# A change to a kernel

A Trainium2 kernel in raw Bass. Each change is traced through the code before it is run; then its result is given, and at the end why.

## The inputs

From the reference program:

~~~python
kernel_name = 'mk_cond_resid_d4_seqx_r4_45e015'
~~~

The reference program's inputs, by name, type and shape:

~~~text
x: float32 [2, 1024, 256]
cond_1024: float32 [2, 256]
L0_cond_W_q: float32 [256, 256]
L0_cond_b_q: float32 [256]
L0_cond_W_kv: float32 [256, 512]
L0_cond_b_kv: float32 [512]
L0_cond_no_op_k: float32 [1, 16, 1, 16]
L0_cond_no_op_v: float32 [1, 16, 1, 16]
L0_cond_W_proj: float32 [256, 256]
L0_cond_b_proj: float32 [256]
L1_cond_router_w: float32 [8, 256]
L1_cond_router_t_w: float32 [8, 256]
L1_cond_router_bias: float32 [8]
L1_cond_sw1: float32 [512, 256]
L1_cond_sw3: float32 [512, 256]
L1_cond_sw2: float32 [256, 512]
L1_cond_rw1: float32 [8, 128, 256]
L1_cond_rw2: float32 [8, 256, 128]
L2_cond_weight_matrix: float32 [512, 256]
L2_cond_W_proj: float32 [256, 256]
L2_cond_b_proj: float32 [256]
L3_cond_Wx: float32 [256, 1024]
L3_cond_Wh: float32 [256, 1024]
L3_cond_b: float32 [1024]
~~~

## The kernel

This version passes the check below. Parts that the changes do not touch are left out, as marked.

~~~python
from contextlib import ExitStack
import concourse.bass as bass
from concourse import mybir
F32 = mybir.dt.float32
ALU = mybir.AluOpType
ACT = mybir.ActivationFunctionType
AX = mybir.AxisListType
PE_ENGINE = mybir.EngineType.PE
P = 128
B, T, D = 2, 1024, 256
C = D // P
HEADS = 16
HS = 512
E = 8
G4 = 4 * D
TOP_K = 2
EPS = 1e-9
U = 8
NB = U * B
BATCHES = T // U
LEAD = 3
READY = 2 * U
J = 4
HC = D // J
GI, GF, GO, GC = 0, 1, 2, 3
UNITS = 3
KS = P // 32
BLOCKS = UNITS * KS
FOLD = (0, 1, 2, 3, 4)
FOLD_1, FOLD_2 = 3, 7
SMALL = {}
def _pack_small():
    at = 0
    for name, width in (("cond", C * B), ("b_q", C), ("b_kv", 2 * C), ("no_k", C), ("no_v", C),
                        ("b_proj2", C), ("router", C * E), ("router_t", C * E), ("router_bias", E),
                        ("head", C * HEADS), ("before", E * E), ("ident", P), ("own", NB), ("pick", P),
                        ("sum_tiles", NB), ("mine", 2 * E), ("b_proj", D)):
        SMALL[name] = (at, at + width)
        at += width
    return at
N_SMALL = _pack_small()
def cond_stack_kernel(nc, x, small, wkv, wq, wproj, up, we, down, wproj2, wu, wx, wh, bias_z, y):
    ctx = ExitStack()
    with ctx:
        def sb(name, shape):
            return ctx.enter_context(nc.sbuf_tensor(name, shape, F32))
        def sem(name):
            return ctx.enter_context(nc.semaphore(name))
# ... lines 49 to 52 left out
        up_sb = sb("up_sb", [P, C, J, 4 * P])
        we_sb = sb("we_sb", [P, C, D])
# ... lines 55 to 60 left out
        def part(name, pattern=None, **kw):
            ap = small_sb[:, SMALL[name][0]:SMALL[name][1]]
            return ap.rearrange(pattern, **kw) if pattern else ap
# ... lines 64 to 72 left out
        before = part("before", "p (e f) -> p e f", e=E)
# ... lines 74 to 86 left out
        value_w = sb("value_w", [P, D])
# ... lines 88 to 91 left out
        down_e = sb("down_e", [P, BLOCKS, D])
# ... lines 93 to 97 left out
        x1_first = sb("x1_first", [P, C, J, 32])
        fall_both = sb("fall_both", [P, 2, E])
        w1 = sb("w1", [B * HEADS, NB])
        w1_own = sb("w1_own", [P, NB])
        x1 = sb("x1", [P, C, J, 32])
# ... lines 103 to 126 left out
        half_act = sb("half_act", [P, P])
# ... lines 128 to 131 left out
        hid_t = sb("hid_t", [P, BLOCKS * 32])
# ... lines 133 to 136 left out
        WIN = 2 * U
        h_ring = sb("h_ring", [P, U, C, WIN])
        NCELL = C * B
# ... lines 140 to 143 left out
        BANK = 512
        psum = ctx.enter_context(nc.psum_tensor("psum", [P, 8 * BANK], F32))
        bank = [psum[:, n * BANK:(n + 1) * BANK] for n in range(8)]
# ... lines 147 to 150 left out
        T_I, Z_C = 3 * BANK + HC, 4 * BANK
# ... lines 152 to 154 left out
        def by_row(ap):
            return ap.rearrange("p (c r) -> p c r", r=32)
# ... lines 157 to 161 left out
        cell_c = cell_all.rearrange("p (q k) -> p q k", k=4)[:, :, 3]
        units = bank[5]
        scores_b = bank[5][0:B * HEADS, 0:NB]
        route_b = bank[5][:, 32:32 + E]
        partial_b = bank[7][:, 0:D]
        x3_b = bank[7][:, D:D + C * NB].rearrange("p (c t) -> p c t", c=C)
        attn_b = bank[7][:, D + C * NB:D + 2 * C * NB].rearrange("p (c t) -> p c t", c=C)
        scores_first_b = bank[6][0:B * HEADS, 64:64 + LEAD * NB]
        attn_first_b = bank[6][:, 128:128 + 2 * C * NB].rearrange("p (c n t) -> p c n t", c=C, n=2)
# ... lines 171 to 198 left out
        xa_in = sem("xa_in")
        x_ready = sem("x_ready")
        first_scores = sem("first_scores")
        first_w1 = sem("first_w1")
        w1_out = sem("w1_out")
        own_first = sem("own_first")
        own_out = sem("own_out")
        attn_made = sem("attn_made")
        x1_out = sem("x1_out")
# ... lines 208 to 210 left out
        ratio_out = sem("ratio_out")
        s_in = sem("s_in")
        s_out = sem("s_out")
        inv_in = sem("inv_in")
        inv_out = sem("inv_out")
        stream_made = sem("stream_made")
        gate_step = sem("gate_step")
        gates_out = sem("gates_out")
        up_made = sem("up_made")
        gelu_out = sem("gelu_out")
        hid_a_out = sem("hid_a_out")
        hid_s_out = sem("hid_s_out")
        hid_e_out = sem("hid_e_out")
        hid_st = sem("hid_st")
        hid_e0t = sem("hid_e0t")
        hid_e1t = sem("hid_e1t")
        down_made = sem("down_made")
        partial_out = sem("partial_out")
        x3_made = sem("x3_made")
        x3_out = sem("x3_out")
        moved = sem("moved")
        bias_scaled = sem("bias_scaled")
        x_bias = sem("x_bias")
        f_based = sem("f_based")
        i_based = sem("i_based")
        x_injected = sem("x_injected")
# ... lines 237 to 253 left out
        def _(sp):
            sp.dma_start(small_sb[:, :], small).then_inc(small_in, 16)
            sp.dma_start(wkv_sb[:], wkv).then_inc(w_in["wkv"], 16)
            sp.dma_start(wq_sb[:], wq).then_inc(w_in["wq"], 16)
            sp.dma_start(x_first[:].rearrange("p n c t -> p n (c t)"),
                         x[0:LEAD].rearrange("n p k -> p n k")).then_inc(w_in["x_first"], 16)
            for name, dst, src in (("wproj", wproj_sb, wproj), ("we", we_sb, we), ("down", down_sb, down),
                                   ("up", up_sb, up), ("wproj2", wproj2_sb, wproj2), ("wu", wu_sb, wu)):
                sp.dma_start(dst[:], src).then_inc(w_in[name], 16)
            sp.dma_start(bias_sb[:], bias_z).then_inc(w_in["bias_z"], 16)
            sp.dma_start(wx_sb[:], wx).then_inc(w_in["wx"], 16)
            sp.dma_start(wh_sb[:], wh).then_inc(w_in["wh"], 16)
            def load_a(n):
                sp.dma_start(x_a[:].rearrange("p c t -> p (c t)"), n).then_inc(xa_in, 16)
            def load_s(n):
                sp.dma_start(x_s[:].rearrange("p c t -> p (c t)"), n).then_inc(xs_in, 16)
            load_a(x[LEAD - 1])
            load_s(x[LEAD])
            sp.wait_ge(xa_in, 16)
            sp.wait_ge(xs_in, 16)
            sp.sem_inc(x_ready, READY + U)
            with sp.Fori(0, BATCHES) as i:
                sp.wait_ge(x1_out, i * U + (READY + U))
                load_a(x[bass.ds(i + LEAD, 1), :, :].rearrange("n p k -> p (n k)"))
                sp.wait_ge(route_made, i * U + (READY + U))
                load_s(x[bass.ds(i + (LEAD + 1), 1), :, :].rearrange("n p k -> p (n k)"))
                sp.wait_ge(xa_in, i * 16 + 32)
                sp.wait_ge(xs_in, i * 16 + 32)
                sp.sem_inc(x_ready, U)
                sp.wait_ge(y_made, i * U + U)
                sp.dma_start(y[bass.ds(i, 1), :, :].rearrange("n p k -> p (n k)"),
                             y_sb[:].rearrange("p c t -> p (c t)")).then_inc(y_stored, 16)
            sp.wait_ge(y_stored, 16 * (BATCHES + 1))
        @block.gpsimd
        def _(pool):
# ... lines 289 to 295 left out
            pool.sem_inc(h_read, READY + U)
            pool.memset(w1_own[:, :], 0.0).then_inc(cleared, 1)
            pool.memset(value_w[:, :], 0.0).then_inc(cleared, 1)
            pool.memset(own_both[:, :], 0.0).then_inc(cleared, 1)
            pool.memset(x1_first[:], 0.0).then_inc(cleared, 1)
            pool.memset(x1[:], 0.0).then_inc(cleared, 1)
            pool.memset(route_t[:, :], 0.0).then_inc(cleared, 1)
            pool.memset(h_ring[:, :, :, :], 0.0).then_inc(cleared, 1)
            pool.memset(one[:, :], 1.0).then_inc(cleared, 1)
            pool.memset(half[:, :], 0.5).then_inc(cleared, 1)
            pool.wait_ge(cleared, 9)
            pool.memset(w1_own[32:33, :], 1.0).then_inc(cleared, 1)
            pool.memset(own_both[32:33, :], 1.0).then_inc(cleared, 1)
            pool.wait_ge(cleared, 11)
            def add_eight(terms, out, at):
                pool.wait_ge(gate_step, at)
                pool.tensor_tensor(terms[:, :, 0:4], terms[:, :, 0:4], terms[:, :, 4:8], ALU.add).then_inc(gate_step, 1)
                pool.wait_ge(gate_step, at + 1)
                pool.tensor_tensor(terms[:, :, 0:2], terms[:, :, 0:2], terms[:, :, 2:4], ALU.add).then_inc(gate_step, 1)
                pool.wait_ge(gate_step, at + 2)
                pool.tensor_tensor(out, terms[:, :, 0:1], terms[:, :, 1:2], ALU.add).then_inc(gate_step, 1)
            def gates(count, u_tanh):
                rivals = sel[:, :].unsqueeze(1).to_broadcast([P, E, E])
                own_sel = sel[:, :].unsqueeze(2).to_broadcast([P, E, E])
                pool.sem_clear(gate_step)
                pool.wait_ge(fall_out, count)
                pool.tensor_tensor(num[:, :], one[:, :], u_tanh, ALU.add)
                pool.tensor_tensor(rest[:, :], one[:, :], u_tanh, ALU.subtract).then_inc(ratio_in, U)
                pool.wait_ge(ratio_out, count)
                pool.tensor_tensor(num[:, :], num[:, :], ratio[:, :], ALU.mult).then_inc(gate_step, 1)
                for k in range(4):
# ... lines 327 to 329 left out
                pool.tensor_tensor(rest[:, :], num[:, :], one[:, :], ALU.add).then_inc(s_in, U)
                pool.wait_ge(s_out, count)
                pool.tensor_tensor(sel[:, :], s_all[:, :], router_bias, ALU.add).then_inc(gate_step, 1)
                pool.wait_ge(gate_step, 6)
# ... lines 334 to 357 left out
                pool.tensor_tensor(comb_b[:, :], top[:, :], bad[:, :].to_broadcast([P, E]),
                                   ALU.mult).then_inc(gate_step, 1)
                pool.wait_ge(inv_out, count)
                pool.tensor_tensor(comb[:, :], s_top[:, :], inv[:, :].to_broadcast([P, E]),
                                   ALU.mult).then_inc(gate_step, 1)
# ... lines 363 to 368 left out
                pool.wait_ge(gate_step, 30)
            def weigh(count):
                pool.wait_ge(gelu_out, count)
                return pool.tensor_tensor(hid_e[:, :].rearrange("p (e n) -> p e n", e=2), gelu_act[:, :, :],
                                          gate_w[:, :].unsqueeze(2).to_broadcast([P, 2, P]), ALU.mult)
            def move():
                return pool.tensor_copy(x3[:, :, 0:NB], x3[:, :, NB:2 * NB])
            gates(U, fall_both[:, 0, :])
            weigh(U).then_inc(hid_e_out, U)
# ... lines 378 to 391 left out
                pool.tensor_tensor(y_sb[:, :, :], x3[:, :, 0:NB], half_h[:, :, :], ALU.add).then_inc(y_made, U)
                pool.wait_ge(y_made, i * U + U)
                move().then_inc(moved, U)
        @block.scalar
        def _(act):
            act.preload_act_table_set("gelu_and_others")
            def fall_tanh(count):
                act.wait_ge(route_made, count)
                nc.scalar.activation(fall[:, :], route_b, ACT.Tanh, scale=-1.0 / 32).then_inc(fall_out, U)
            def unit_acts(count):
                act.wait_ge(up_made, count)
                nc.scalar.activation(half_act[:, :], units[:, 0:P], ACT.Tanh, scale=0.5)
                nc.scalar.activation(gelu_act[:, :, :].rearrange("p e n -> p (e n)"), units[:, 2 * P:4 * P],
                                     ACT.Gelu).then_inc(gelu_out, U)
            def take_partial(count, up_to):
                act.wait_ge(down_made, count)
                nc.scalar.activation(partial[:, :], partial_b, ACT.Copy).then_inc(partial_out, up_to)
            act.wait_ge(first_scores, 1)
            act.wait_ge(score_out, 2)
            nc.scalar.activation(w1_first[:, :], scores_first_b, ACT.Tanh, bias=score_b[:, 0:1],
                                 scale=0.5).then_inc(first_w1, 1)
            act.wait_ge(route_made, READY)
            nc.scalar.activation(fall_both[:, :, :], route_first_b, ACT.Tanh, scale=-1.0 / 32).then_inc(fall_out, READY)
            def take_fold(k):
                act.wait_ge(fold_made, k + 1)
                nc.scalar.activation(down_e[:, k, :], bank[FOLD[k % len(FOLD)]][:, 0:D], ACT.Copy,
                                     scale=(0.5 if k < KS else 1.0) / (1 + TOP_K)).then_inc(fold_out, 1)
            for k in range(FOLD_1):
                take_fold(k)
            unit_acts(U)
            act.wait_ge(u_in_out, 1)
            nc.scalar.activation(u_act[:, :, :], u_in[:, :, :], ACT.Gelu).then_inc(u_out, 1)
            for k in range(FOLD_1, BLOCKS):
                take_fold(k)
            act.wait_ge(hid_e_out, U)
            unit_acts(2 * U)
            take_partial(READY, READY)
            with act.Fori(READY, READY + T, U) as t:
                for u in range(U):
                    now = act.snap(t + (u + 1))
                    step = slice(u * B, (u + 1) * B)
                    act.wait_ge(f_turned, now)
                    nc.scalar.activation(f_act[:, :].rearrange("p (c b) -> p c b", b=B),
                                         by_row(t_f)[:, :, step], ACT.Tanh).then_inc(a_f, 1)
                    act.wait_ge(i_and_c_in, act.snap(t * 2 + (2 * u + 2)))
                    nc.scalar.activation(i_and_c_out.rearrange("p g (c b) -> p g c b", b=B),
                                         i_and_c[:, :, :, step], ACT.Tanh).then_inc(terms_in, 1)
                    act.wait_ge(o_made, now)
                    nc.scalar.activation(o_act[:, :].rearrange("p (c b) -> p c b", b=B),
                                         by_row(z_o)[:, :, step], ACT.Tanh)
                    act.wait_ge(cell, now)
                    nc.scalar.activation(c_tanh, cell_c, ACT.Tanh).then_inc(cell_tanh, 1)
                    if u == 2:
                        take_partial(now, U)
                    elif u == 1:
                        fall_tanh(now)
                        nc.scalar.activation(w1[:, :], scores_b, ACT.Tanh, bias=score_b[:, 0:1],
                                             scale=0.5).then_inc(w1_out, U)
                    elif u == 5:
                        unit_acts(now)
        @block.vector
        def _(dve):
            def pairs(ap):
                return ap.unsqueeze(2).to_broadcast([P, C, B])
            nc.vector.memset(partial_b, 0.0).then_inc(bank_clear, 1)
            nc.vector.memset(cell_all, 0.0).then_inc(bank_clear, 1)
            nc.vector.memset(addend[:, :], 1.0).then_inc(terms_set, 1)
            nc.vector.memset(o_act[:, :], 0.0).then_inc(terms_set, 1)
            dve.wait_ge(cleared, 11)
# ... lines 461 to 468 left out
            dve.wait_ge(diff_made, 2)
            for dst, src in ((k_heads, k_diff), (v_heads, v_diff)):
                for m in range(C):
                    nc.vector.tensor_tensor(dst[:, m, :, :],
                                            head[:, m, :].unsqueeze(1).to_broadcast([P, B, HEADS]),
                                            src[:, m, :].unsqueeze(2).to_broadcast([P, B, HEADS]),
                                            ALU.mult).then_inc(heads_made, 1)
            dve.wait_ge(score_made, 1)
            nc.vector.tensor_copy(score_w[:, :, :].rearrange("p c r -> p (c r)"),
                                  bank[1][:, 0:C * B * HEADS]).then_inc(score_out, 1)
            nc.vector.tensor_scalar(score_b[:, :], bank[2][0:B * HEADS, 0:1], 0.5, None,
                                    ALU.mult).then_inc(score_out, 1)
            def mask(src, done, up_to):
                nc.vector.scalar_tensor_tensor(out=w1_own[0:B * HEADS, :], in0=src, scalar=1.0, in1=own,
                                               op0=ALU.add, op1=ALU.mult).then_inc(done, up_to)
            def invert_ratio(count):
                dve.wait_ge(ratio_in, count)
                nc.vector.reciprocal(ratio[:, :], rest[:, :]).then_inc(ratio_out, U)
            def invert_s(count):
                dve.wait_ge(s_in, count)
                nc.vector.reciprocal(s_all[:, :], rest[:, :]).then_inc(s_out, U)
            def invert_inv(count):
                dve.wait_ge(inv_in, count)
                nc.vector.reciprocal(inv[:, :], den_eps[:, :]).then_inc(inv_out, U)
            def attended(dst, attn, src):
                nc.vector.tensor_tensor(dst[:, :, :, 0:NB], attn.unsqueeze(2).to_broadcast([P, C, J, NB]),
                                        src.unsqueeze(2).to_broadcast([P, C, J, NB]), ALU.add).then_inc(x1_out, U)
            def hidden_a(count):
                dve.wait_ge(gelu_out, count)
                nc.vector.scalar_tensor_tensor(out=hid_a[:, :], in0=half_act[:, :], scalar=1.0, in1=units[:, 0:P],
                                               op0=ALU.add, op1=ALU.mult).then_inc(hid_a_out, U)
            def hidden_s(count):
                dve.wait_ge(hid_a_out, count)
                nc.vector.tensor_tensor(hid_s[:, :], hid_a[:, :], units[:, P:2 * P], ALU.mult).then_inc(hid_s_out, U)
            def turn(unit, src, done, up_to):
                nc.vector.transpose(hid_t[:, unit * P:(unit + 1) * P], src).then_inc(done, up_to)
            def layer3(up_to):
                nc.vector.tensor_tensor(x3[:, :, NB:2 * NB].rearrange("p c (u b) -> p c u b", b=B),
                                        x3_b.rearrange("p c (u b) -> p c u b", b=B),
                                        cond_t[:, :, :].unsqueeze(2).to_broadcast([P, C, U, B]),
                                        ALU.add).then_inc(x3_out, up_to)
            def bias_x(up_to):
                nc.vector.tensor_copy(z_x, bias_sb[:, :, :]).then_inc(x_bias, up_to)
            def base_f(up_to):
                nc.vector.tensor_copy(z_f, z_x[:, GF, :]).then_inc(f_based, up_to)
            dve.wait_ge(w_in["we"], 16)
            for c in range(C):
                at = we_sb[:, c, c * P:(c + 1) * P]
                nc.vector.tensor_tensor(at, at, ident, ALU.add).then_inc(we_ident, 1)
            dve.wait_ge(value_made, 1)
            nc.vector.tensor_copy(value_w[0:B * HEADS, :], bank[3][0:B * HEADS, 0:D]).then_inc(value_out, 1)
            nc.vector.tensor_tensor(value_w[B * HEADS:B * HEADS + 1, :], bank[3][B * HEADS:B * HEADS + 1, 0:D],
                                    b_proj, ALU.add).then_inc(value_out, 1)
            dve.wait_ge(first_w1, 1)
# ... lines 523 to 526 left out
            mask(w1_first[:, 2 * NB:3 * NB], own_first, 1)
            dve.wait_ge(value_made, 2)
            nc.vector.tensor_copy(route_t[0:B, :], route_t_b).then_inc(value_out, 1)
            dve.wait_ge(w_in["x_first"], 16)
            dve.wait_ge(attn_made, 1)
            attended(x1_first, attn_first_b[:, :, 0, :], x_first[:, 0, :, :])
            attended(x1, attn_first_b[:, :, 1, :], x_first[:, 1, :, :])
            invert_ratio(U)
            invert_s(U)
            hidden_a(U)
            hidden_s(U)
            dve.wait_ge(hid_s_out, U)
            turn(0, hid_s[:, :], hid_st, READY)
            dve.wait_ge(u_made, 1)
            nc.vector.tensor_tensor(u_in[:, :, :], u_b, pairs(b_proj2), ALU.add).then_inc(u_in_out, 1)
            dve.wait_ge(w_in["bias_z"], 16)
            nc.vector.tensor_scalar(bias_sb[:, 0:GC, :], bias_sb[:, 0:GC, :], 0.5, None,
                                    ALU.mult).then_inc(bias_scaled, 1)
            dve.wait_ge(w_in["wx"], 16)
# ... lines 546 to 551 left out
            turn(1, hid_e[:, 0:P], hid_e0t, READY)
            turn(2, hid_e[:, P:2 * P], hid_e1t, READY)
            invert_ratio(2 * U)
            dve.wait_ge(w_in["wh"], 16)
            nc.vector.tensor_scalar(wh_sb[:, :, 0:GC * D], wh_sb[:, :, 0:GC * D], 0.25, None,
                                    ALU.mult).then_inc(wh_scaled, 1)
            nc.vector.tensor_scalar(wh_sb[:, :, GC * D:], wh_sb[:, :, GC * D:], 0.5, None,
                                    ALU.mult).then_inc(wh_scaled, 1)
            invert_s(2 * U)
            hidden_a(2 * U)
            hidden_s(2 * U)
            dve.wait_ge(fold_out, BLOCKS)
            dve.wait_ge(terms_set, 2)
            nc.vector.memset(factor, 0.0).then_inc(terms_set, 1)
            dve.wait_ge(terms_set, 3)
            nc.vector.memset(factor_q[:, :, 3], 0.5).then_inc(terms_set, 1)
            nc.vector.tensor_scalar(c_tanh.rearrange("p (c b) -> p c b", b=B), cond, 2.0, None,
                                    ALU.mult).then_inc(terms_set, 1)
            dve.wait_ge(bias_scaled, 1)
            bias_x(READY)
            dve.wait_ge(x3_made, READY)
            dve.wait_ge(cond_done, 1)
            layer3(READY)
            dve.wait_ge(hid_s_out, 2 * U)
            turn(0, hid_s[:, :], hid_st, U)
            invert_inv(2 * U)
# ... lines 578 to 580 left out
            def close(slot):
                nc.vector.scalar_tensor_tensor(out=h_ring[:, slot, :, WIN - B:WIN],
                                               in0=o_act[:, :].rearrange("p (c b) -> p c b", b=B), scalar=1.0,
                                               in1=c_tanh.rearrange("p (c b) -> p c b", b=B),
                                               op0=ALU.add, op1=ALU.mult).then_inc(hid, 1)
            with dve.Fori(READY, READY + T, U) as t:
                now = t
                for u in range(U):
# ... lines 589 to 593 left out
                    if u == 0:
                        nc.vector.tensor_copy(z_i, z_x[:, GI, :]).then_inc(i_based, U)
                        nc.vector.transpose(z_c, z_x[:, GC, :])
                        nc.vector.transpose(z_o, z_x[:, GO, :]).then_inc(x_turned, U)
                    elif u == 1:
                        dve.wait_ge(x_ready, now)
                        dve.wait_ge(stream_made, now)
                        attended(x1, attn_b, x_a[:, :, :])
                    elif u == 2:
                        turn(2, hid_e[:, P:2 * P], hid_e1t, U)
                    elif u == 3:
                        dve.wait_ge(w1_out, now)
                        mask(w1[:, :], own_out, U)
                    elif u == 4:
                        invert_s(now)
                        dve.wait_ge(x3_made, now)
                        dve.wait_ge(moved, now)
                        layer3(U)
                    elif u == 7:
                        hidden_s(now)
                        invert_inv(now)
                        dve.wait_ge(hid_s_out, now)
                        turn(0, hid_s[:, :], hid_st, U)
                    dve.wait_ge(f_made, now)
                    nc.vector.transpose(t_f, z_f).then_inc(f_turned, 1)
# ... lines 619 to 629 left out
                    if u == 1:
                        dve.wait_ge(hid_e_out, now)
                        turn(1, hid_e[:, 0:P], hid_e0t, U)
                    elif u == 2:
                        invert_ratio(now)
                    elif u == 5:
                        bias_x(U)
                    elif u == 6:
                        hidden_a(now)
            dve.wait_ge(cell_tanh, READY + T)
            close(U - 1)
        @block.tensor
        def _(pe):
            pe.wait_ge(bank_clear, 2)
            pe.wait_ge(small_in, 16)
            pe.wait_ge(w_in["wkv"], 16)
            for m in range(2 * C):
                for c in range(C):
                    last = nc.tensor.matmul(bank[0][:, m * B:(m + 1) * B], wkv_sb[:, c, m * P:(m + 1) * P],
                                            cond[:, c, :], start=(c == 0), stop=(c == C - 1))
            last.then_inc(kv_made, 1)
            pe.wait_ge(w_in["wq"], 16)
            pe.wait_ge(heads_made, C)
            for c in range(C):
                for m in range(C):
                    nc.tensor.matmul(bank[1][:, c * B * HEADS:(c + 1) * B * HEADS],
                                     wq_sb[:, m, c * P:(c + 1) * P],
                                     k_heads[:, m, :, :].rearrange("p b h -> p (b h)"),
                                     start=(m == 0), stop=(m == C - 1))
            for m in range(C):
                last = nc.tensor.matmul(bank[2][0:B * HEADS, 0:1], k_heads[:, m, :, :].rearrange("p b h -> p (b h)"),
                                        b_q[:, m:m + 1], start=(m == 0), stop=(m == C - 1))
            last.then_inc(score_made, 1)
            def scores():
                for c in range(C):
                    nc.tensor.matmul(scores_b, score_w[:, c, :], x_s[:, c, :], start=(c == 0), stop=(c == C - 1))
            def attend(attn, weights):
                for c in range(C):
                    for j in range(J):
                        last = nc.tensor.matmul(attn[32 * j:32 * (j + 1), c],
                                                value_w[:, c * P + 32 * j:c * P + 32 * (j + 1)], weights,
                                                start=True, stop=True, skip_group_check=True)
                return last
            def route(out, src):
                for c in range(C):
                    for j in range(J):
                        nc.tensor.matmul(out[32 * j:32 * (j + 1), :], src[:, c, j, :], router[:, c, :],
                                         start=(c == 0), stop=False, skip_group_check=True)
                nc.tensor.matmul(out, pick, route_t[:, :], start=False, stop=True,
                                 skip_group_check=True).then_inc(route_made, U)
            def up_mm(c, src):
                for j in range(J):
                    last = nc.tensor.matmul(units[32 * j:32 * (j + 1), :], src[:, c, 0, :], up_sb[:, c, j, :],
                                            start=(c == 0), stop=(c == C - 1), skip_group_check=True)
                return last
            def tile_mm(j, lhs, rhs, first):
                return nc.tensor.matmul(partial_b[32 * j:32 * j + NB, :], lhs, rhs, start=first, stop=False,
                                        skip_group_check=True)
            def stream_mm(src):
                for c in range(C):
                    last = tile_mm(c, src[:, c, 0, 0:NB], we_sb[:, c, :], True)
                return last
            def down_mm(unit):
                for k in range(KS):
                    blk = unit * KS + k
                    last = tile_mm((3, 0, 1, 2)[k], hid_t[:, blk * 32:blk * 32 + NB], down_e[:, blk, :],
                                   unit == 0 and k in (0, KS - 1))
                return last
            def sum_mm():
                for c in range(C):
                    for j in range(J):
                        last = nc.tensor.matmul(x3_b[32 * j:32 * (j + 1), c, :],
                                                partial[:, c * P + 32 * j:c * P + 32 * (j + 1)], sum_tiles,
                                                start=True, stop=True, skip_group_check=True)
                return last
            wh_v = wh_sb[:, :, :].rearrange("p c (g j m) -> p c g j m", g=4, j=J)
            wx_v = wx_sb[:, :, :].rearrange("p c (g j m) -> p c g j m", g=4, j=J)
            def inject():
                for c in range(C):
                    for j in range(J):
                        last = nc.tensor.matmul(z_x[32 * j:32 * j + NB, :, :], x3[:, c, NB:2 * NB], wx_v[:, c, :, j, :],
                                                start=False, stop=(c == C - 1), skip_group_check=True)
                return last
            pe.wait_ge(w_in["wproj"], 16)
            pe.wait_ge(heads_made, 2 * C)
            for m in range(C):
                nc.tensor.matmul(bank[3][0:B * HEADS, 0:D], v_heads[:, m, :, :].rearrange("p b h -> p (b h)"),
                                 wproj_sb[:, m, :], start=(m == 0), stop=(m == C - 1), skip_group_check=True)
            for m in range(C):
                last = nc.tensor.matmul(bank[3][B * HEADS:B * HEADS + 1, 0:D], no_v[:, m:m + 1], wproj_sb[:, m, :],
                                        start=(m == 0), stop=(m == C - 1), skip_group_check=True)
            last.then_inc(value_made, 1)
            for c in range(C):
                last = nc.tensor.matmul(route_t_b, cond[:, c, :], router_t[:, c, :],
                                        start=(c == 0), stop=(c == C - 1))
            last.then_inc(value_made, 1)
            pe.wait_ge(w_in["x_first"], 16)
            pe.wait_ge(score_out, 1)
            for c in range(C):
                last = nc.tensor.matmul(scores_first_b.rearrange("p (n t) -> p n t", n=LEAD),
                                        score_w[:, c, :], x_first[:, :, c, :], start=(c == 0), stop=(c == C - 1))
            last.then_inc(first_scores, 1)
            pe.wait_ge(value_out, 2)
            pe.wait_ge(own_first, 1)
            attend(attn_first_b, own_both[:, :].rearrange("p (n t) -> p n t", n=2)).then_inc(attn_made, 1)
            pe.wait_ge(value_out, 3)
            pe.wait_ge(x1_out, U)
            route(route_first_b[:, 0, :], x1_first)
            pe.wait_ge(x1_out, 2 * U)
            route(route_first_b[:, 1, :], x1)
            def fold(k):
                if k >= len(FOLD):
                    pe.wait_ge(fold_out, k - len(FOLD) + 1)
                for c in range(C):
                    last = nc.tensor.matmul(bank[FOLD[k % len(FOLD)]][:, 0:D], down_sb[:, c, k, :], we_sb[:, c, :],
                                            start=(c == 0), stop=(c == C - 1))
                last.then_inc(fold_made, 1)
            pe.wait_ge(we_ident, C)
            pe.wait_ge(w_in["down"], 16)
            for k in range(FOLD_1):
                fold(k)
            pe.wait_ge(w_in["up"], 16)
            pe.wait_ge(fall_out, READY)
            for c in range(C):
                last = up_mm(c, x1_first)
            last.then_inc(up_made, U)
            stream_mm(x1_first).then_inc(stream_made, READY)
            pe.wait_ge(w_in["wproj2"], 16)
            for m in range(C):
                for c in range(C):
                    last = nc.tensor.matmul(u_b[:, m, :],
                                            wproj2_sb[:, c, m * P:(m + 1) * P],
                                            cond[:, c, :], start=(c == 0), stop=(c == C - 1))
            last.then_inc(u_made, 1)
            for k in range(FOLD_1, FOLD_2):
                fold(k)
            pe.wait_ge(hid_s_out, U)
            for c in range(C):
                last = up_mm(c, x1)
            last.then_inc(up_made, U)
            pe.wait_ge(w_in["wu"], 16)
            pe.wait_ge(u_out, 1)
            for c in range(C):
                for m in range(C):
                    last = nc.tensor.matmul(cond_b[:, c, :], wu_sb[:, m, c * P:(c + 1) * P],
                                            u_act[:, m, :], start=(m == 0), stop=(m == C - 1))
            last.then_inc(cond_made, 1)
            for k in range(FOLD_2, BLOCKS):
                fold(k)
            pe.wait_ge(hid_e1t, READY)
            pe.wait_ge(fold_out, BLOCKS)
            for unit in range(UNITS):
                last = down_mm(unit)
            last.then_inc(down_made, READY)
            pe.wait_ge(partial_out, READY)
            sum_mm().then_inc(x3_made, READY)
            pe.wait_ge(wx_scaled, 1)
            pe.wait_ge(x3_out, READY)
            pe.wait_ge(x_bias, READY)
            inject().then_inc(x_injected, READY)
            pe.wait_ge(own_first, 2)
            attend(attn_b, w1_own[:, :])
            stream_mm(x1)
            pe.wait_ge(wh_scaled, 2)
            def recur_row(z, g, row, prev):
                for c in range(C):
                    for j in range(J):
                        last = nc.tensor.matmul(z[32 * j:32 * j + row + B, :],
                                                h_ring[:, prev, c, WIN - B - row:WIN], wh_v[:, c, g, j, :],
                                                start=False, stop=(c == C - 1), skip_group_check=True)
                return last
            def recur_column(z, g, row, prev):
                for m in range(C):
                    for c in range(C):
                        for j in range(J):
                            last = nc.tensor.matmul(by_row(z)[32 * j:32 * (j + 1), m, row:row + B],
                                                    wh_v[:, c, g, j, 32 * m:32 * (m + 1)],
                                                    h_ring[:, prev, c, WIN - B:WIN],
                                                    start=False, stop=(c == C - 1), skip_group_check=True)
                return last
            with nc.Fori(READY, READY + T, U, engines=(PE_ENGINE,), head_slot={PE_ENGINE: 0}) as t:
                for u in range(U):
                    prev = (u - 1) % U
                    now = pe.snap(t + (u + 1))
                    pe.wait_ge(hid, now)
                    if u == 0:
                        pe.wait_ge(f_based, now)
                    recur_row(z_f, GF, u * B, prev).then_inc(f_made, 1)
                    if u == 0:
                        pe.wait_ge(i_based, now)
                    recur_row(z_i, GI, u * B, prev).then_inc(i_made, 1)
                    if u == 0:
                        pe.wait_ge(x_turned, now)
                    recur_column(z_c, GC, u * B, prev).then_inc(i_and_c_in, 1)
                    recur_column(z_o, GO, u * B, prev).then_inc(o_made, 1)
                    if u == 0:
                        pe.wait_ge(hid_st, now)
                        down_mm(0).then_inc(stream_made, U)
                    elif u == 1:
                        pe.wait_ge(x1_out, now)
                        pe.wait_ge(x_ready, now)
                        scores()
                        route(route_b, x1)
                    elif u == 2:
                        pe.wait_ge(hid_e0t, now)
                        down_mm(1)
                        pe.wait_ge(hid_e1t, now)
                        down_mm(2).then_inc(down_made, U)
                    elif u == 3:
                        pe.wait_ge(partial_out, now)
                        sum_mm()
                        pe.wait_ge(own_out, now)
                        attend(attn_b, w1_own[:, :])
                        stream_mm(x1).then_inc(x3_made, U)
                    elif u == 4:
                        up_mm(0, x1)
                    elif u == 5:
                        up_mm(1, x1).then_inc(up_made, U)
                    elif u == 6:
                        pe.wait_ge(x_bias, now)
                        inject().then_inc(x_injected, U)
_INS = ("x", "small", "wkv", "wq", "wproj", "up", "we", "down", "wproj2", "wu", "wx", "wh", "bias_z")
def kernel(**inputs):
    import numpy as np
    import concourse.bacc as bacc
    from concourse.bass_utils import run_bass_kernel_spmd
    a = {k: np.asarray(v) for k, v in inputs.items()}
    def fold_rows(w):
        n = w.shape[1]
        return w.reshape(4, 2, 32, n).transpose(0, 2, 1, 3).reshape(P, C, n)
    def fold_cols(w):
        n = w.shape[0]
        return w.reshape(n, 4, 2, 32).transpose(0, 2, 1, 3).reshape(n, D)
    def plain_rows(w):
        return w.reshape(-1, P, w.shape[1]).transpose(1, 0, 2)
    def vector(v):
        return plain_rows(v.reshape(-1, 1))[:, :, 0]
    def on_rows(w, first=0):
        out = np.zeros((P, w.shape[1]), w.dtype)
        out[first:first + w.shape[0]] = w
        return out
    f = np.float32
    heads = (np.arange(D)[:, None] // (D // HEADS) == np.arange(HEADS)[None, :]).astype(f)
    before = (np.arange(E)[None, :] < np.arange(E)[:, None]).astype(f).reshape(1, E * E)
# ... lines 874 to 898 left out
    ups = fold_rows(np.concatenate(ups).T).reshape(P, C, J, 4 * P)
    sw2 = a["L1_cond_sw2"].reshape(D, J, 1, KS, 32)
    rw2 = a["L1_cond_rw2"].reshape(J, 2, D, KS, 32).transpose(2, 0, 1, 3, 4)
    downs = np.concatenate([sw2, rw2], axis=2).transpose(0, 2, 3, 1, 4).reshape(D, BLOCKS * P)
    downs = fold_rows(downs).reshape(P, C, BLOCKS, P)
# ... lines 904 to 921 left out
    for name in _INS:
        v = np.ascontiguousarray(arrays[name])
        feed[f"in_{name}"] = v
        args.append(nc.dram_tensor(f"in_{name}", v.shape, mybir.dt.from_np(v.dtype), kind="ExternalInput").ap())
    args.append(nc.dram_tensor("out_y", (BATCHES, P, C * NB), F32, kind="ExternalOutput").ap())
# ... lines 927 to 932 left out
~~~

## The check

Each version is built for the chip and then run in the instruction-level simulator with its race detector on. The run must end, and the outputs must be finite and agree with the reference within bounds. A version can fail by a data race, a semaphore race, a deadlock, NaN or inf, wrong values, a read of memory that it has not written, or a refusal by the build. The simulator fills memory that was never written with NaN and refuses most reads of bytes that still belong to an earlier tile.

## Change 1, to the kernel above

~~~diff
--- before.py
+++ after.py
@@ -217,6 +217,8 @@
         gate_step = sem("gate_step")
         gates_out = sem("gates_out")
         up_made = sem("up_made")
+        up_e_made = sem("up_e_made")
+        half_out = sem("half_out")
         gelu_out = sem("gelu_out")
         hid_a_out = sem("hid_a_out")
         hid_s_out = sem("hid_s_out")
@@ -398,11 +400,16 @@
             def fall_tanh(count):
                 act.wait_ge(route_made, count)
                 nc.scalar.activation(fall[:, :], route_b, ACT.Tanh, scale=-1.0 / 32).then_inc(fall_out, U)
-            def unit_acts(count):
+            def shared_act(count):
                 act.wait_ge(up_made, count)
-                nc.scalar.activation(half_act[:, :], units[:, 0:P], ACT.Tanh, scale=0.5)
+                nc.scalar.activation(half_act[:, :], units[:, 0:P], ACT.Tanh, scale=0.5).then_inc(half_out, U)
+            def expert_act(count):
+                act.wait_ge(up_e_made, count)
                 nc.scalar.activation(gelu_act[:, :, :].rearrange("p e n -> p (e n)"), units[:, 2 * P:4 * P],
                                      ACT.Gelu).then_inc(gelu_out, U)
+            def unit_acts(count):
+                shared_act(count)
+                expert_act(count)
             def take_partial(count, up_to):
                 act.wait_ge(down_made, count)
                 nc.scalar.activation(partial[:, :], partial_b, ACT.Copy).then_inc(partial_out, up_to)
@@ -441,14 +448,16 @@
                                          by_row(z_o)[:, :, step], ACT.Tanh)
                     act.wait_ge(cell, now)
                     nc.scalar.activation(c_tanh, cell_c, ACT.Tanh).then_inc(cell_tanh, 1)
-                    if u == 2:
+                    if u == 3:
                         take_partial(now, U)
                     elif u == 1:
                         fall_tanh(now)
                         nc.scalar.activation(w1[:, :], scores_b, ACT.Tanh, bias=score_b[:, 0:1],
                                              scale=0.5).then_inc(w1_out, U)
                     elif u == 5:
-                        unit_acts(now)
+                        shared_act(now)
+                    elif u == 7:
+                        expert_act(now)
         @block.vector
         def _(dve):
             def pairs(ap):
@@ -494,7 +503,7 @@
                 nc.vector.tensor_tensor(dst[:, :, :, 0:NB], attn.unsqueeze(2).to_broadcast([P, C, J, NB]),
                                         src.unsqueeze(2).to_broadcast([P, C, J, NB]), ALU.add).then_inc(x1_out, U)
             def hidden_a(count):
-                dve.wait_ge(gelu_out, count)
+                dve.wait_ge(half_out, count)
                 nc.vector.scalar_tensor_tensor(out=hid_a[:, :], in0=half_act[:, :], scalar=1.0, in1=units[:, 0:P],
                                                op0=ALU.add, op1=ALU.mult).then_inc(hid_a_out, U)
             def hidden_s(count):
@@ -533,6 +542,7 @@
             attended(x1, attn_first_b[:, :, 1, :], x_first[:, 1, :, :])
             invert_ratio(U)
             invert_s(U)
+            dve.wait_ge(gelu_out, U)
             hidden_a(U)
             hidden_s(U)
             dve.wait_ge(hid_s_out, U)
@@ -558,6 +568,7 @@
             nc.vector.tensor_scalar(wh_sb[:, :, GC * D:], wh_sb[:, :, GC * D:], 0.5, None,
                                     ALU.mult).then_inc(wh_scaled, 1)
             invert_s(2 * U)
+            dve.wait_ge(gelu_out, 2 * U)
             hidden_a(2 * U)
             hidden_s(2 * U)
             dve.wait_ge(fold_out, BLOCKS)
@@ -606,6 +617,7 @@
                         mask(w1[:, :], own_out, U)
                     elif u == 4:
                         invert_s(now)
+                    elif u == 5:
                         dve.wait_ge(x3_made, now)
                         dve.wait_ge(moved, now)
                         layer3(U)
@@ -665,9 +677,8 @@
                     nc.tensor.matmul(scores_b, score_w[:, c, :], x_s[:, c, :], start=(c == 0), stop=(c == C - 1))
             def attend(attn, weights):
                 for c in range(C):
-                    for j in range(J):
-                        last = nc.tensor.matmul(attn[32 * j:32 * (j + 1), c],
-                                                value_w[:, c * P + 32 * j:c * P + 32 * (j + 1)], weights,
+                    for j in range(0, P, 64):
+                        last = nc.tensor.matmul(attn[j:j + 64, c], value_w[:, c * P + j:c * P + j + 64], weights,
                                                 start=True, stop=True, skip_group_check=True)
                 return last
             def route(out, src):
@@ -677,23 +688,27 @@
                                          start=(c == 0), stop=False, skip_group_check=True)
                 nc.tensor.matmul(out, pick, route_t[:, :], start=False, stop=True,
                                  skip_group_check=True).then_inc(route_made, U)
-            def up_mm(c, src):
+            SHARED, EXPERTS, ALL = slice(0, 2 * P), slice(2 * P, 4 * P), slice(0, 4 * P)
+            def up_mm(c, which, first, src):
                 for j in range(J):
-                    last = nc.tensor.matmul(units[32 * j:32 * (j + 1), :], src[:, c, 0, :], up_sb[:, c, j, :],
-                                            start=(c == 0), stop=(c == C - 1), skip_group_check=True)
+                    last = nc.tensor.matmul(units[32 * j:32 * (j + 1), which], src[:, c, 0, :], up_sb[:, c, j, which],
+                                            start=first, stop=not first, skip_group_check=True)
                 return last
-            def tile_mm(j, lhs, rhs, first):
-                return nc.tensor.matmul(partial_b[32 * j:32 * j + NB, :], lhs, rhs, start=first, stop=False,
-                                        skip_group_check=True)
+            def up_all(src):
+                up_mm(1, ALL, True, src)
+                up_mm(0, EXPERTS, False, src).then_inc(up_e_made, U)
+                up_mm(0, SHARED, False, src).then_inc(up_made, U)
             def stream_mm(src):
-                for c in range(C):
-                    last = tile_mm(c, src[:, c, 0, 0:NB], we_sb[:, c, :], True)
+                for j in range(J):
+                    c, half_of = j // 2, slice(j % 2 * P, (j % 2 + 1) * P)
+                    last = nc.tensor.matmul(partial_b[32 * j:32 * j + NB, half_of], src[:, c, 0, 0:NB],
+                                            we_sb[:, c, half_of], start=True, stop=False, skip_group_check=True)
                 return last
             def down_mm(unit):
                 for k in range(KS):
                     blk = unit * KS + k
-                    last = tile_mm((3, 0, 1, 2)[k], hid_t[:, blk * 32:blk * 32 + NB], down_e[:, blk, :],
-                                   unit == 0 and k in (0, KS - 1))
+                    last = nc.tensor.matmul(partial_b[32 * k:32 * k + NB, :], hid_t[:, blk * 32:blk * 32 + NB],
+                                            down_e[:, blk, :], start=False, stop=False, skip_group_check=True)
                 return last
             def sum_mm():
                 for c in range(C):
@@ -750,9 +765,7 @@
                 fold(k)
             pe.wait_ge(w_in["up"], 16)
             pe.wait_ge(fall_out, READY)
-            for c in range(C):
-                last = up_mm(c, x1_first)
-            last.then_inc(up_made, U)
+            up_all(x1_first)
             stream_mm(x1_first).then_inc(stream_made, READY)
             pe.wait_ge(w_in["wproj2"], 16)
             for m in range(C):
@@ -764,9 +777,8 @@
             for k in range(FOLD_1, FOLD_2):
                 fold(k)
             pe.wait_ge(hid_s_out, U)
-            for c in range(C):
-                last = up_mm(c, x1)
-            last.then_inc(up_made, U)
+            pe.wait_ge(gelu_out, U)
+            up_all(x1)
             pe.wait_ge(w_in["wu"], 16)
             pe.wait_ge(u_out, 1)
             for c in range(C):
@@ -789,7 +801,6 @@
             inject().then_inc(x_injected, READY)
             pe.wait_ge(own_first, 2)
             attend(attn_b, w1_own[:, :])
-            stream_mm(x1)
             pe.wait_ge(wh_scaled, 2)
             def recur_row(z, g, row, prev):
                 for c in range(C):
@@ -812,8 +823,6 @@
                     prev = (u - 1) % U
                     now = pe.snap(t + (u + 1))
                     pe.wait_ge(hid, now)
-                    if u == 0:
-                        pe.wait_ge(f_based, now)
                     recur_row(z_f, GF, u * B, prev).then_inc(f_made, 1)
                     if u == 0:
                         pe.wait_ge(i_based, now)
@@ -823,31 +832,33 @@
                     recur_column(z_c, GC, u * B, prev).then_inc(i_and_c_in, 1)
                     recur_column(z_o, GO, u * B, prev).then_inc(o_made, 1)
                     if u == 0:
+                        stream_mm(x1)
                         pe.wait_ge(hid_st, now)
                         down_mm(0).then_inc(stream_made, U)
                     elif u == 1:
                         pe.wait_ge(x1_out, now)
-                        pe.wait_ge(x_ready, now)
                         scores()
                         route(route_b, x1)
                     elif u == 2:
                         pe.wait_ge(hid_e0t, now)
                         down_mm(1)
+                    elif u == 3:
                         pe.wait_ge(hid_e1t, now)
-                        down_mm(2).then_inc(down_made, U)
-                    elif u == 3:
+                        down_mm(2)
+                        pe.wait_ge(own_out, now)
+                        attend(attn_b, w1_own[:, :]).then_inc(down_made, U)
+                    elif u == 4:
                         pe.wait_ge(partial_out, now)
-                        sum_mm()
-                        pe.wait_ge(own_out, now)
-                        attend(attn_b, w1_own[:, :])
-                        stream_mm(x1).then_inc(x3_made, U)
-                    elif u == 4:
-                        up_mm(0, x1)
+                        sum_mm().then_inc(x3_made, U)
+                        up_mm(1, SHARED, True, x1)
                     elif u == 5:
-                        up_mm(1, x1).then_inc(up_made, U)
+                        up_mm(0, ALL, False, x1).then_inc(up_made, U)
                     elif u == 6:
                         pe.wait_ge(x_bias, now)
                         inject().then_inc(x_injected, U)
+                    else:
+                        pe.wait_ge(hid_s_out, now)
+                        up_mm(1, EXPERTS, False, x1).then_inc(up_e_made, U)
 _INS = ("x", "small", "wkv", "wq", "wproj", "up", "we", "down", "wproj2", "wu", "wx", "wh", "bias_z")
 def kernel(**inputs):
     import numpy as np
~~~

### Trace

1. Hunks in order.
- Semaphores `up_e_made` and `half_out` are added.
- ACT: `unit_acts` splits into `shared_act` (reads bank 5, cols 0:128; incs `half_out`) and `expert_act` (cols 256:512; waits `up_e_made`). In the loop they run at u5 and u7. `take_partial` moves from u2 to u3.
- DVE: `hidden_a` waits `half_out`. The prologue gains two `gelu_out` waits. `layer3` moves from u4 to u5.
- PE: `attend` uses 64-column tiles. `up_mm` takes a column slice and a start flag, and `up_all` is new. `stream_mm` uses four quadrants with a column half each. `down_mm` never starts.
- PE prologue: a `gelu_out` wait is added and the last `stream_mm(x1)` is removed.
- PE loop: `f_based` and `x_ready` waits are removed. `stream_mm` is at u0, `down_mm(2)` and `attend` at u3, `sum_mm` at u4, expert `up_mm` at u7.

2. `attend`: outputs start at partitions 0 and 64, with `value_w[:, c*P+j : c*P+j+64]` stationary. Output partition p still receives value column c*128+p. The tile positions are legal. Each product is a single start=True matmul, so cleared bits within bank 7 cost `attend` itself nothing.

3. `stream_mm`: j=0 gives c0, cols 0:128; j=1 gives c0, cols 128:256; j=2 and j=3 do the same for c1. Every (c, half) pair appears once, so the sum over quadrants is unchanged. The Trainium skill's PSUM page says a starting matmul clears the whole bank's bits on its quadrant and a non-starting one adds where set, overwrites where clear. So `down_mm(0)` on quadrant k adds on the stream's half and overwrites stale data on the other. Units 1 and 2 then add on all 256 columns.

4. Does another start in bank 7 fall inside that group? In the loop: u0 stream and unit 0, u2 unit 1, u3 unit 2, then `attend` (start), u4 `sum_mm` (start). Both come after the last accumulation. In the prologue, `u_b` and `cond_b` have hidden banks and lie between `stream_mm(x1_first)` and `down_mm`. The old code also needed the stream bits of quadrants 0 and 1 to survive them, and both outputs span all partitions, so they cannot be in bank 7 if the old version was right.

5. Is removing the prologue `stream_mm(x1)` sound? Trip 0, u0 now runs it before `down_mm(0)`. x1 is next written by `attended` at DVE u1, behind `dve.wait_ge(stream_made, now)`. `stream_made` is 16, then 24 after `down_mm(0)`; the wait is for 18. The stream precedes that increment on PE, whose matmuls complete in program order. The previous bank-7 reader, `layer3` at DVE u5, precedes the close that gives `hid` for the next u0. DVE is FIFO.

6. Bank 7 through a trip: DVE u1 reads `attn_b`, and PE's next write (u2) waits `hid_e0t`, which is incremented later in DVE u1. PE u3 ends with `attend(...).then_inc(down_made, U)`: 16 to 24. ACT u3 waits 20, reads, and incs `partial_out` to 24. PE u4 waits 21, then `sum_mm` gives `x3_made` 24. DVE u5 waits 22. No two engines overlap. Second trip: all values rise by 8, with waits 28, 29 and 30 against 32; the last trip has the same offsets.

7. Cycle through u3? ACT u3 needs PE u3, which needs `own_out` from DVE u3 `mask`, which needs `w1_out` from ACT u1. `recur_*` of u3 is issued before those PE waits. The chain goes backwards only.

8. Up groups in bank 5. Loop: u4 starts cols 0:256 for c=1, clearing the bank's bits per quadrant. u5 runs c=0 over all 512 with start=False: it adds on 0:256, overwrites on 256:512. u7 adds c=1 to 256:512. No bank-5 start comes between. The prologue's `up_all` starts ALL with c=1, then adds c=0 to each half. Both values are complete.

9. Who reads bank 5? u5 `up_made` (24 against 22) lets ACT read; `half_out` 24 lets `hidden_a` at u6 (23) read; `hidden_s` at u7 reads 128:256. PE u7 waits `hid_s_out` 24, reached only then from 16. `up_e_made` 24 lets ACT u7 (24) read. No pair overlaps. In the prologue, ACT waits `up_made`, the last part of `up_all`; DVE waits `gelu_out` before `hidden_a`; PE waits `hid_s_out` and `gelu_out` before the second `up_all`.

10. Can PE's `scores()` at next u1 hit ACT's Gelu read of bank 5? PE u1 first waits `hid` for the close of step 0. That close needs `cell_tanh` from ACT u0, queued behind `expert_act`; the ScalarE queue is FIFO. Closed. PE u4 against ACT's `w1` read: `own_out` at u3 already depends on `w1_out`.

11. `gelu_act` and `hid_e`: Gelu now comes at u7. Pool's loop call of `weigh` is hidden, but DVE u1 of the next trip waits `hid_e_out` (26), and gates for the same batch precede it. DVE u4 and u7 need `s_in` and `inv_in`, which come from gates, before `weigh`. PE u7 needs `hidden_s`, placed before `invert_inv`. The visible tail of Pool's loop (y add, move) follows and feeds `moved`, first needed at next u5. No cycle shows. Overwriting `hid_e` follows turn(2) at u2 through `hid_s_out`, PE, then `gelu_out`.

12. `x_ready` removed on PE: DVE u1 waits `x_ready` before `attended`, which incs `x1_out`; PE u1 waits `x1_out` >= 18 with 16 before it. SP incs `x_ready` only after both loads, so `x_s` is covered transitively. Trip 1: 26 needs 32 on both.

13. `f_based` removed on PE: is `z_f` written before `recur_row`? The calls of `base_f` are left out. It takes an amount, as `layer3` and `bias_x` do for a prologue and a loop call, which points to a call ahead of the next close. If so, `hid` covers it by DVE FIFO; if it came after the close, there would be a race. The printed lines do not decide this.

14. `layer3` at u5 precedes `bias_x(U)` in the same step. PE u6 waits `x_bias` 23 (value 24), so `inject` reads the new x3. `hid_e1t` at u3: 24 against 20. Remaining WARs (`partial`, `w1_own`, `hid_t`, `half_act`) cross several `hid` waits.

15. Prologue progress: PE's new `gelu_out` wait needs ACT `unit_acts(U)`, after three folds; PE folds 3 to 6 need at most `fold_out` 3. No deadlock. Two more semaphores and no new buffer raise no space question.

16. Weighing: banks 5 and 7 hold in groups, bits and readers. The riskiest access is `recur_row(z_f...)` without `f_based`, resting on `pe.wait_ge(hid, now)` and a hidden placement. Next is `scores()` over the late Gelu read, closed by that same wait. The forecast is a pass.

Verdict before the run: it passes the check (chance of passing: 82 in 100).

### Result

The version passed the check. It also gave the right result on a Trainium2 chip.

## Why change 1 passed

A near version failed with a data race:

~~~text
PsumBankConflict: PSUM bank conflict (core 0): DVE READ(psum) and the earlier Activation READ(psum) both use PSUM bank 5, partitions 0-31, and nothing orders them: the earlier instruction is Activation instruction #7 and engine DVE is only synchronized with Activation instructions through #6.
Prior Instruction I-393 : ACT Activation out=[dt.float32@gelu_act_set:[[256, 128], [1, 256]]] in=[dt.float32@psum_set+2816:[[4096, 128], [1, 256]], 0, 1, 0] func=ActivationFunctionType.Gelu  update:S[gelu_out]+=8
[cut]
~~~

From that version to this one:

~~~diff
--- before.py
+++ after.py
@@ -543,4 +543,5 @@
             invert_ratio(U)
             invert_s(U)
+            dve.wait_ge(gelu_out, U)
             hidden_a(U)
             hidden_s(U)
@@ -568,4 +569,5 @@
                                     ALU.mult).then_inc(wh_scaled, 1)
             invert_s(2 * U)
+            dve.wait_ge(gelu_out, 2 * U)
             hidden_a(2 * U)
             hidden_s(2 * U)
~~~

The weak place is the prologue. `hidden_a` now waits for `half_out`, which only the Tanh increments, and then reads `units[:, 0:P]` in bank 5. The next Activation instruction, the Gelu, reads `units[:, 2 * P:4 * P]` in the same bank. Different columns do not help: by the Trainium skill's PSUM page, two engines on one bank and quadrant collide, reads included.

The line that holds it is `dve.wait_ge(gelu_out, U)` before `hidden_a(U)`, repeated as `dve.wait_ge(gelu_out, 2 * U)`. The near version lacks both. Its message names the Gelu, Activation #7, with DVE synchronized only through #6. Two first Tanhs, three folds and the unit Tanh make six, so #7 is the first unit's Gelu. Its offset 2816 is 5 * 512 + 256. The DVE reader is not printed; it is likely `hidden_a(U)`. A fault at the second unit alone was not run.

The kernel before the change was safe because `hidden_a` itself waited for `gelu_out`.

In the loop the wait is not needed. The Gelu at u7 waits for `up_e_made`, which PE raises after `pe.wait_ge(hid_s_out, now)`, so `hidden_a` and `hidden_s` have finished. The next PE writer of bank 5 stands behind `hid`.

The trace in hindsight. Step 9 decided it: "DVE waits `gelu_out` before `hidden_a`", together with the loop's chain through `hid_s_out` and `up_e_made`. Step 16 did not rank this pair among the riskiest, though step 9 had closed it.

Step 15's "need at most `fold_out` 3" holds but is loose: `k - len(FOLD) + 1` for k = 6 gives 2. Three folds are taken before `unit_acts(U)`, so its conclusion stands.

Step 13 rests on left-out calls of `base_f`. Step 11 rests on left-out Pool lines, including where `weigh` stands and what first feeds `moved`. Step 5's wait for 18 on DVE uses a left-out definition of `now`. The pass settles these doubts for the simulator, and the chip run gave the right result.

To carry over. When one semaphore over two ScalarE reads of a PSUM bank is split so that VectorE may start after the first, check at every call, prologue included, that the second read is also ordered against VectorE's access to that bank, whatever the columns.
